# Seeding the score banks with the negated row maxima: matmuls split into half-height row tiles on the tensor engine

A Trainium2 kernel in raw Bass, reviewed for correctness before it was run.

## The reference

~~~python
import numpy as np
import jax
import jax.numpy as jnp
def _softmax(x, axis=-1):
    return jax.nn.softmax(x, axis=axis)
def _gelu(x):
    return jax.nn.gelu(x, approximate=True)
def _silu(x):
    return jax.nn.silu(x)
def _sigmoid(x):
    return jax.nn.sigmoid(x)
def _layernorm(x, axis=-1, eps=1e-05):
    m = jnp.mean(x, axis=axis, keepdims=True)
    v = jnp.var(x, axis=axis, keepdims=True)
    return (x - m) / jnp.sqrt(v + eps)
def _scatter_add(tgt, idx, src, axis=0):
    return tgt.at[idx].add(src)
def _segment_sum(src, seg, n):
    return jax.ops.segment_sum(src, seg, n)
kernel_name = 'mk_cond_seq_d1_seqx_r4_7206e9'
def setup_inputs(seed: int=0):
    np.random.seed(seed)
    _w = jnp.asarray
    def _rec_inputs():
        import jax
        import jax.numpy as jnp
        _rk = jax.random.key(seed)
        x = -0.0002928 + 1 * jax.random.normal(jax.random.fold_in(_rk, 1), (16, 256, 256), jnp.float32)
        _lenS = 256 - jax.random.randint(jax.random.fold_in(_rk, 7), (16,), 0, max(1, 256 // 4) + 1, jnp.int32)
        _lenS2 = 256 - jax.random.randint(jax.random.fold_in(_rk, 8), (16,), 0, max(1, 256 // 4) + 1, jnp.int32)
        cond_1024 = 0.000887014 + 1.03683 * jax.random.normal(jax.random.fold_in(_rk, 11), (16, 256), jnp.float32)
        return (x, cond_1024)
    x, cond_1024 = _rec_inputs()
    def _L0_cond_setup():
        import jax, jax.numpy as jnp
        import numpy as np
        B, N, D = (2, 512, 256)
        H, HD = (16, 64)
        E, DD = (8, 1024)
        EPS = 1e-05
        def _ln(x, g, b):
            m = jnp.mean(x, axis=-1, keepdims=True)
            v = jnp.var(x, axis=-1, keepdims=True)
            return (x - m) * jax.lax.rsqrt(v + EPS) * g + b
        key = jax.random.key(seed)
        ks = jax.random.split(key, 16)
        s = 0.02
        return {'x': jax.random.normal(ks[0], (B, N, D), jnp.float32), 't': jax.random.normal(ks[1], (B, 1, D), jnp.float32), 'W_ada': jax.random.normal(ks[2], (D, D), jnp.float32) * s, 'b_ada': jnp.zeros((D,), jnp.float32), 'ln1_g': jnp.ones((D,), jnp.float32), 'ln1_b': jnp.zeros((D,), jnp.float32), 'Wqkv': jax.random.normal(ks[3], (3 * H * HD, D), jnp.float32) * s, 'qn_g': jnp.ones((HD,), jnp.float32), 'qn_b': jnp.zeros((HD,), jnp.float32), 'kn_g': jnp.ones((HD,), jnp.float32), 'kn_b': jnp.zeros((HD,), jnp.float32), 'Wout': jax.random.normal(ks[4], (D, H * HD), jnp.float32) * s, 'mlp_g': jnp.ones((D,), jnp.float32), 'mlp_b': jnp.zeros((D,), jnp.float32), 'Wgate': jax.random.normal(ks[5], (E, D), jnp.float32) * s, 'fc1s': jax.random.normal(ks[6], (E, DD, D), jnp.float32) * s, 'b1s': jnp.zeros((E, DD), jnp.float32), 'fc2s': jax.random.normal(ks[7], (E, D, DD), jnp.float32) * s, 'b2s': jnp.zeros((E, D), jnp.float32)}
    _L0_cond_all = _L0_cond_setup()
    _L0_cond_in = {k: v for k, v in _L0_cond_all.items() if k in ('W_ada', 'b_ada', 'ln1_g', 'ln1_b', 'Wqkv', 'qn_g', 'qn_b', 'kn_g', 'kn_b', 'Wout', 'mlp_g', 'mlp_b', 'Wgate', 'fc1s', 'b1s', 'fc2s', 'b2s')}
    del _L0_cond_all
    return {'x': x, 'cond_1024': cond_1024, 'L0_cond_W_ada': _L0_cond_in['W_ada'], 'L0_cond_b_ada': _L0_cond_in['b_ada'], 'L0_cond_ln1_g': _L0_cond_in['ln1_g'], 'L0_cond_ln1_b': _L0_cond_in['ln1_b'], 'L0_cond_Wqkv': _L0_cond_in['Wqkv'], 'L0_cond_qn_g': _L0_cond_in['qn_g'], 'L0_cond_qn_b': _L0_cond_in['qn_b'], 'L0_cond_kn_g': _L0_cond_in['kn_g'], 'L0_cond_kn_b': _L0_cond_in['kn_b'], 'L0_cond_Wout': _L0_cond_in['Wout'], 'L0_cond_mlp_g': _L0_cond_in['mlp_g'], 'L0_cond_mlp_b': _L0_cond_in['mlp_b'], 'L0_cond_Wgate': _L0_cond_in['Wgate'], 'L0_cond_fc1s': _L0_cond_in['fc1s'], 'L0_cond_b1s': _L0_cond_in['b1s'], 'L0_cond_fc2s': _L0_cond_in['fc2s'], 'L0_cond_b2s': _L0_cond_in['b2s']}
def reference(x, cond_1024, L0_cond_W_ada, L0_cond_b_ada, L0_cond_ln1_g, L0_cond_ln1_b, L0_cond_Wqkv, L0_cond_qn_g, L0_cond_qn_b, L0_cond_kn_g, L0_cond_kn_b, L0_cond_Wout, L0_cond_mlp_g, L0_cond_mlp_b, L0_cond_Wgate, L0_cond_fc1s, L0_cond_b1s, L0_cond_fc2s, L0_cond_b2s):
    import jax
    import jax.numpy as jnp
    def _L0_cond_ref(x, t, W_ada, b_ada, ln1_g, ln1_b, Wqkv, qn_g, qn_b, kn_g, kn_b, Wout, mlp_g, mlp_b, Wgate, fc1s, b1s, fc2s, b2s):
        import jax, jax.numpy as jnp
        import numpy as np
        B, N, D = (2, 512, 256)
        H, HD = (16, 64)
        E, DD = (8, 1024)
        EPS = 1e-05
        def _ln(x, g, b):
            m = jnp.mean(x, axis=-1, keepdims=True)
            v = jnp.var(x, axis=-1, keepdims=True)
            return (x - m) * jax.lax.rsqrt(v + EPS) * g + b
        b, n, d = x.shape
        shift = jax.nn.silu(t) @ W_ada.T + b_ada
        h = _ln(x, ln1_g, ln1_b) + shift
        qkv = (h @ Wqkv.T).reshape(b, n, 3, H, HD)
        q = _ln(qkv[:, :, 0].transpose(0, 2, 1, 3), qn_g, qn_b)
        k = _ln(qkv[:, :, 1].transpose(0, 2, 1, 3), kn_g, kn_b)
        v = qkv[:, :, 2].transpose(0, 2, 1, 3)
        scores = jnp.einsum('bhnd,bhmd->bhnm', q, k) / jnp.sqrt(jnp.float32(HD))
        attn = jax.nn.softmax(scores, axis=-1)
        o = jnp.einsum('bhnm,bhmd->bhnd', attn, v)
        o = o.transpose(0, 2, 1, 3).reshape(b, n, H * HD)
        x = x + o @ Wout.T
        tok = x.reshape(-1, d)
        bs = tok.shape[0]
        gate = jax.nn.softmax(tok @ Wgate.T, axis=-1)
        k_cap = bs // E
        vals, idx = jax.lax.top_k(gate.T, k_cap)
        idx_flat = idx.T.reshape(-1)
        w = vals.T
        g = _ln(tok[idx_flat], mlp_g, mlp_b).reshape(k_cap, E, d)
        y = jnp.einsum('ked,ehd->keh', g, fc1s) + b1s
        y = jax.nn.gelu(y, approximate=True)
        y = jnp.einsum('keh,edh->ked', y, fc2s) + b2s
        y = y * w[..., None]
        tok = tok.at[idx_flat].add(y.reshape(-1, d))
        return tok.reshape(x.shape)
    x = _L0_cond_ref(x, cond_1024[:, None, :], L0_cond_W_ada, L0_cond_b_ada, L0_cond_ln1_g, L0_cond_ln1_b, L0_cond_Wqkv, L0_cond_qn_g, L0_cond_qn_b, L0_cond_kn_g, L0_cond_kn_b, L0_cond_Wout, L0_cond_mlp_g, L0_cond_mlp_b, L0_cond_Wgate, L0_cond_fc1s, L0_cond_b1s, L0_cond_fc2s, L0_cond_b2s)
    return x
_drawn_inputs = setup_inputs
def setup_inputs(seed=0):
    import zlib
    import numpy as np
    out = dict(_drawn_inputs(seed))
    spreads = {'L0_cond_b_ada': (0.0, 0.387),
     'L0_cond_ln1_g': (1.0, 0.6),
     'L0_cond_ln1_b': (0.0, 0.392),
     'L0_cond_qn_g': (1.0, 0.6),
     'L0_cond_qn_b': (0.0, 0.8),
     'L0_cond_kn_g': (1.0, 0.6),
     'L0_cond_kn_b': (0.0, 2.0),
     'L0_cond_mlp_g': (1.0, 0.6),
     'L0_cond_mlp_b': (0.0, 2.0),
     'L0_cond_b1s': (0.0, 0.8),
     'L0_cond_b2s': (0.0, 0.421)}
    factors = {}
    for name, (base, spread) in spreads.items():
        noise = np.random.default_rng([zlib.crc32(name.encode()), seed]).standard_normal(out[name].shape)
        drawn = base * np.exp(spread * noise) if base else spread * noise
        out[name] = jnp.asarray(drawn.astype(out[name].dtype))
    for name, factor in factors.items():
        out[name] = (out[name] * factor).astype(out[name].dtype)
    return out
~~~

## The kernel before

This version passed the check below.

Parts that the change does not touch are left out, as marked.

~~~python
import numpy as np
import concourse.bass as bass
from concourse import mybir
from contextlib import ExitStack
F32 = mybir.dt.float32
F32R = mybir.dt.float32r
BF16 = mybir.dt.bfloat16
I32 = mybir.dt.int32
U32 = mybir.dt.uint32
ALU = mybir.AluOpType
ACT = mybir.ActivationFunctionType
AX = mybir.AxisListType
P = 128
B, N, D = 16, 256, 256
H, HD = 16, 64
E, DD = 8, 1024
TOK = B * N
CAP = TOK // E
EPS = 1e-5
TT = N // P
DC = D // P
HC = DD // P
UNITS = H // 2
GU = UNITS // 2
GW = GU * 2 * HD
TILES = TOK // P
KT = CAP // P
ROW = D + E
BIG = 4096.0
BITS = 30
STEPS = BITS // 2
UPPER_STEPS = 7
UNROLLED = 4
FIRST_LOOPED, LAST_LOOPED = 2, B - 3
CHUNKS = {(7, 0): ("q", 0), (7, 1): ("k", 0), (0, 0): ("q", 1), (0, 1): ("k", 1), (1, 0): ("v", 0), (1, 1): ("v", 1),
          (3, 0): ("q", 0), (3, 1): ("k", 0), (4, 0): ("q", 1), (4, 1): ("k", 1), (5, 0): ("v", 0), (5, 1): ("v", 1)}
ODD_STEPS = (0, 1, 7)
# ... lines 38 to 75 left out
COUNTS = make_counts()
# ... lines 77 to 113 left out
def over_batches(eng, batch):
    batch(-1, cur=False, nxt=True, prv=False)
    batch(0, cur=True, nxt=True, prv=False)
    batch(1, cur=True, nxt=True, prv=True)
    with eng.Fori(FIRST_LOOPED, LAST_LOOPED + 1) as b:
        batch(b, cur=True, nxt=True, prv=True)
    batch(B - 2, cur=True, nxt=True, prv=True)
    batch(B - 1, cur=True, nxt=False, prv=True)
    batch(B, cur=False, nxt=False, prv=True)
def build(nc, x, condT, w_adaT, vecs, w_qkvT, w_outT, w_gateT, experts, b2s, consts, out):
    ctx = ExitStack()
    with ctx:
        place = [ctx]
        def sb(name, shape, dt=F32):
            return place[0].enter_context(nc.sbuf_tensor(name, shape, dt))
        def ps(name, shape):
            return ctx.enter_context(nc.psum_tensor(name, shape, F32))
        def sem(name):
            return ctx.enter_context(nc.semaphore(name))
        rows_dram = nc.dram_tensor("rows_dram", [TOK, ROW], F32, kind="Internal").ap()
        NV = vecs.shape[1]
        NCON = consts.shape[1]
# ... lines 136 to 144 left out
        AT = 3 * P + 33
        same_low_a = con[:, AT:AT + 8]
        same_tile = con[:, AT + 8:AT + 8 + 4 * KT]
        neg_ident = sb("neg_ident", [P, P], BF16)
        same_b = sb("same_b", [P, P], BF16)
        logit = sb("logit", [P, TILES, E])
        NH = 4 * GU * 2
# ... lines 152 to 168 left out
        bias1 = sb("bias1", [P, DC, B])
        w_hi = sb("w_hi", [P, DC, 3 * H * HD], F32R)
        w_lo = sb("w_lo", [P, DC, 3 * H * HD], F32R)
        wo_sb = sb("wo_sb", [P, UNITS, D])
        wo_hi = sb("wo_hi", [P, UNITS, D], F32R)
# ... lines 174 to 186 left out
        V = [sb(f"V{i}", [P, TT, GW]) for i in range(2)]
        ones = sb("ones", [P, HD])
        qkT = [sb(f"qkT{i}", [P, 2 * N]) for i in range(2)]
        qk_hi = [sb(f"qk_hi{i}", [P, 2 * N], F32R) for i in range(2)]
# ... lines 191 to 203 left out
        NP = 2 * P
# ... lines 205 to 225 left out
        RA, RB = 32, 16
        AK = P // RB
# ... lines 228 to 261 left out
        mx = ps("mx", [P, 1024])
        sc = ps("sc", [P, 1024])
        av = ps("av", [P, 512])
        con_in = sem("con_in")
# ... lines 266 to 379 left out
        def split_qk(w, g, c):
            return w[:, c, 0:2 * H * HD].rearrange("p (a g n) -> p g a n", a=2, g=2)[:, g, :, :]
        def three_passes(psum, l_hi, l_lo, r_hi, r_lo, first, last):
            nc.tensor.matmul(psum, l_lo, r_hi, start=first, stop=False)
            nc.tensor.matmul(psum, l_hi, r_lo, start=False, stop=False)
            return nc.tensor.matmul(psum, l_hi, r_hi, start=False, stop=last)
        fc2_bank = (sc[:, 0:D], sc[:, 512:512 + D], av[:, 0:D], pq[:, 0:D])
        def over_experts(eng, expert):
            expert(0, 0, 0)
# ... lines 389 to 412 left out
        def phase23_sync(sp):
            need = Need(sp)
            sp.wait_ge(logits_ready, 1)
            sp.dma_start(b2_sb[:, :, :].rearrange("p e d -> p (e d)"),
                         b2s.rearrange("(o e) d -> o (e d)", o=1).to_broadcast([P, E * D])).then_inc(b2_in, 16)
            def load(e, par):
                src = experts[e] if isinstance(e, int) else experts[bass.ds(e, 1)].rearrange("o p n -> p (o n)")
# ... lines 420 to 506 left out
        def phase23_tensor(pe):
            pe.wait_ge(gates_ready, 1)
            for blk in range(2):
                ins = nc.tensor.transpose(mx[:, blk * P:(blk + 1) * P],
                                          gates[:, blk * 16:(blk + 1) * 16, :].rearrange("p t e -> p (t e)"), ident)
            ins.then_inc(gates_transposed, 1)
            def totals(step):
                pe.wait_ge(counted_ready, step)
                nc.tensor.matmul(av[:, 0:3], same_b[:, :], cnt[:, :], start=True, stop=True).then_inc(totals_ready, 1)
            for step in range(UPPER_STEPS):
                totals(step + 1)
# ... lines 518 to 520 left out
            pe.wait_ge(n4_ready, 1)
            nc.tensor.matmul(av[:, 4:8], earlier_tile, n4[:, :], start=True, stop=False)
            nc.tensor.matmul(av[:, 4:8], same_expert, d4[:, :], start=False, stop=True).then_inc(firsts_ready, 1)
            pe.wait_ge(rank_ready, 1)
            for blk in range(2):
                ins = nc.tensor.transpose(mx[:, 512 + blk * P:512 + (blk + 1) * P], rank[:, blk, :], ident)
            ins.then_inc(rank_transposed, 1)
            pe.wait_ge(hot_ready, 1)
            for t in range(TILES):
                for e in range(E):
                    q = 32 * (e % 4)
                    c = t * E + e
                    ins = nc.tensor.matmul(ch[e // 4][q:q + RA, 0:2 * RB], one_a[:, :, c], val_b[:, :, :, c].rearrange("p v b -> p (v b)"),
                                           start=(t == 0), stop=(t == TILES - 1))
            ins.then_inc(lists_ready, 1)
            pe.wait_ge(index_a_ready, 1)
            for h in range(2):
                ins = nc.tensor.matmul(pq[:, h * 4 * KT:(h + 1) * 4 * KT], spread_a[:, h, :, :].rearrange("p a b -> p (a b)"), same_tile,
                                       start=True, stop=True)
            ins.then_inc(lists_spread, 1)
            for k in range(KT):
                pe.wait_ge(first_gathered[k], 16)
                for c in range(DC):
                    ins = nc.tensor.transpose(ch[c][:, k * P:(k + 1) * P], got[0][:, k, c * P:(c + 1) * P], ident)
            ins.then_inc(first_transposed, 1)
            def expert(e, pair, par):
# ... lines 547 to 551 left out
                for hc in range(HC):
                    if not (isinstance(e, int) and e == 0 and hc < 2):
                        pe.wait_ge(gelu_done, e * HC + hc - 1)
                    for c in range(DC):
                        cols = slice(hc * P, (hc + 1) * P)
                        ins = three_passes(ch[hc % 2][:, :], w1_hi[:, c, cols], w1_lo[:, c, cols], gT_hi[:, c, :], gT_lo[:, c, :],
                                           c == 0, c == DC - 1)
                    ins.then_inc(fc1_done, 1)
                if not is_last(e):
                    pe.wait_ge(gathered[1 - par], (next_pair(pair, par) + 1 - par) * (16 * KT))
                    for c in range(DC):
                        for k in range(KT):
                            ins = nc.tensor.transpose(mx[:, c * CAP + k * P:c * CAP + (k + 1) * P], got[1 - par][:, k, c * P:(c + 1) * P], ident)
                    ins.then_inc(g_transposed, 1)
                pe.wait_ge(w2_hi_ready, e + 1)
                w_lo_wait(pe, 2, e)
                for k in range(KT):
                    if not (isinstance(e, int) and e == 0):
                        pe.wait_ge(fc2_read, (e - 1) * KT + k + 1)
                    for hc in range(HC):
                        if k == 0:
                            pe.wait_ge(y_split, e * HC + hc + 1)
                        rows = slice(k * P, (k + 1) * P)
                        ins = three_passes(fc2_bank[k], yT_hi[:, hc, rows], yT_lo[:, hc, rows], w2_hi[par][:, hc, :], w2_lo[par][:, hc, :],
                                           hc == 0, hc == HC - 1)
                    ins.then_inc(fc2_done, 1)
            over_experts(pe, expert)
        def phase23_vector(dve, chain, last_rows):
            V_ = nc.vector
            thr_i = kept[:, 3:4].bitcast(I32)
            dve.wait_ge(dve_read, 2 * B)
            chain(V_.tensor_reduce(top[:, :], logit[:, :, :], AX.X, ALU.max))
            top3 = top[:, :].rearrange("p (t o) -> p t o", o=1).to_broadcast([P, TILES, E])
            V_.tensor_tensor(gates[:, :, :], logit[:, :, :], top3, ALU.subtract).then_inc(logits_ready, 1)
            dve.wait_ge(exp_done, 1)
# ... lines 587 to 590 left out
            V_.tensor_copy(tile_b[:, :].rearrange("p (t e) -> p t e", e=E),
                           tileno.rearrange("p (t o) -> p t o", o=1).to_broadcast([P, TILES, E]))
            V_.memset(d4[:, :], 0.0)
            for k in range(3):
# ... lines 595 to 599 left out
            def search_step(of, totals):
                chain(V_.tensor_tensor(trial[:, :], bits[:, :], thr_i.to_broadcast([P, 3]), ALU.bitwise_or))
                for k in range(3):
                    ins = V_.tensor_scalar(hit[:, k, :], of, trial[:, k:k + 1].bitcast(F32), 0.0, ALU.is_ge, ALU.add, accum_out=cnt[:, k:k + 1])
# ... lines 604 to 649 left out
            V_.tensor_tensor(val_b[:, 1, :, :], one_b[:, :, :],
                             tile_b[:, :].rearrange("p (o n) -> p o n", o=1).to_broadcast([P, RB, TILES * E]), ALU.mult)
            for a in range(RA):
                ins = V_.tensor_scalar(one_a[:, a, :], rank_hi_b[:, :], float(a), None, ALU.is_equal)
# ... lines 654 to 662 left out
            for h in range(2):
                ins = V_.tensor_tensor(spread_a[:, h, :, :], index_a[:, h, :].rearrange("p (o b) -> p o b", o=1).to_broadcast([P, AK, RB]),
                                       same_low_a.rearrange("p (a o) -> p a o", o=1).to_broadcast([P, AK, RB]), ALU.mult)
            ins.then_inc(index_a_ready, 1)
            dve.wait_ge(lists_spread, 1)
# ... lines 668 to 709 left out
        def times_rstd(par, c):
            r = rstd[par][:, c * 8:(c + 1) * 8].rearrange("p (h o) -> p h o", o=1).to_broadcast([P, 8, HD])
            return nc.vector.tensor_tensor(qn[par][:, c, :].rearrange("p (h d) -> p h d", d=HD),
                                     raw[:, c, :].rearrange("p (h d) -> p h d", d=HD), r, ALU.mult)
        def sync_batch(sp):
            need = Need(sp)
# ... lines 716 to 733 left out
        def _(sp):
# ... lines 735 to 739 left out
            for g in range(2):
                for c in range(DC):
                    src = w_qkvT[:, c, 0:2 * H * HD].rearrange("p (a g n) -> p g a n", a=2, g=2)[:, g, :, :]
                    sp.dma_start(raw_qk(g, c), src).then_inc(wqk_in[g][c], 16)
                if g == 0:
                    for c in range(DC):
                        sp.dma_start(raw_v(c), w_qkvT[:, c, 2 * H * HD:3 * H * HD]).then_inc(wv_in, 16)
            sp.dma_start(wo_sb[:, :, :], w_outT).then_inc(wsmall_in, 16)
            sp.dma_start(wg_sb[:, :, :], w_gateT).then_inc(wsmall_in, 16)
# ... lines 749 to 751 left out
        def _(pool):
# ... lines 753 to 772 left out
            for c in range(DC):
                pool.wait_ge(wv_hi_ready, c + 1)
                ins = nc.gpsimd.tensor_tensor(w_lo[:, c, 2 * H * HD:], raw_v(c), w_hi[:, c, 2 * H * HD:].bitcast(F32), ALU.subtract)
                ins.then_inc(w_lo_rest_ready, 1)
            for c in range(DC):
# ... lines 778 to 811 left out
        def _(act):
# ... lines 813 to 825 left out
            def weights_high(g):
# ... lines 827 to 829 left out
                if g == 0:
                    act.wait_ge(wv_in, DC * 16)
                    for c in range(DC):
                        nc.scalar.activation(w_hi[:, c, 2 * H * HD:], raw_v(c), ACT.Copy).then_inc(wv_hi_ready, 1)
            def chunk(b, hp, pos):
                key = (hp, pos)
# ... lines 836 to 848 left out
            def batch(b, cur, nxt, prv):
                for hp in range(UNITS):
# ... lines 851 to 880 left out
                    if cur:
                        need(scored, u + 1)
                        need(attended, u - 1)
                        nc.scalar.activation(prob[hp % 2][:, :], sc[:, :], ACT.Exp, scale=HD ** -0.5).then_inc(prob_ready, 1)
                    if (cur and hp > 0) or (hp == 0 and prv):
                        need(divided, u)
# ... lines 887 to 906 left out
        def _(dve):
# ... lines 908 to 911 left out
            def silu_of_condition():
# ... lines 913 to 916 left out
                dve.wait_ge(con_in, 16)
                nc.vector.tensor_scalar(neg_ident[:, :], ident, -1.0, None, ALU.mult).then_inc(consts_ready, 1)
                nc.vector.tensor_copy(same_b[:, :], same_expert).then_inc(consts_ready, 1)
            def shift():
# ... lines 921 to 925 left out
            def centre(g, c):
                w4 = raw_qk(g, c).rearrange("p a (h d) -> p (a h) d", d=HD)
                means = w_means[:, 2 * g + c, :]
                dve.wait_ge(wqk_in[g][c], 16)
                chain(nc.vector.tensor_reduce(means, w4, AX.X, ALU.add))
                chain(nc.vector.tensor_scalar(means, means, 1.0 / HD, None, ALU.mult))
                nc.vector.tensor_tensor(w4, w4, means.rearrange("p (h o) -> p h o", o=1).to_broadcast([P, 2 * GU * 2, HD]),
                                        ALU.subtract).then_inc(w_centred, 1)
            def first_low_parts():
# ... lines 935 to 952 left out
                    ins = nc.vector.tensor_scalar(xh2[:, t, :], tok[:, t, :], mv[:, 2 + t, 0:1],
                                                  rstd[0][:, NH + 2 + t:NH + 3 + t], ALU.subtract, ALU.mult)
                ins.then_inc(xh2_ready, 1)
            def normalise(b, hp):
                g = b * 2 + (1 if hp == 0 else 2)
                need(rstd_ready, through("newton", b, hp))
                need(qk_transposed, (g - 1) * GU)
                for c in range(4):
                    ins = times_rstd(1 if hp == 0 else 0, c)
                ins.then_inc(qn_ready, 1)
            def input_rows(factors):
                for t in range(TT):
                    ins = nc.vector.tensor_scalar(xh[:, t, :], x_sb[:, t, :], mv[:, t, 0:1],
                                                  factors[:, NH + t:NH + t + 1], ALU.subtract, ALU.mult)
                ins.then_inc(xh_ready, 1)
            def last_rows():
                row_stats(tok, 2)
                nc.vector.tensor_scalar(var[:, NH + 2:NH + 4], mv[:, 2:4, 1], 0.5, 0.5 * EPS, ALU.mult, ALU.add).then_inc(var_ready, 1)
                need(rstd_ready, through("newton", B - 1, 4) + 1)
                for t in range(TT):
                    ins = nc.vector.tensor_scalar(xh2[:, t, :], tok[:, t, :], mv[:, 2 + t, 0:1],
                                                  rstd[0][:, NH + 2 + t:NH + 3 + t], ALU.subtract, ALU.mult)
                ins.then_inc(xh2_ready, 1)
            def head_sums(b, hp, pos):
                name, t = CHUNKS[hp, pos]
                c = 2 * t + pos
                need(act_read, through("act", b, (hp, pos)))
                nc.vector.tensor_reduce(ssum[:, c * 8:(c + 1) * 8],
                                        sq[c % 2][:, :].rearrange("p (h d) -> p h d", d=HD), AX.X, ALU.add).then_inc(chunk_summed, 1)
            need(x_in, 16)
            row_stats(x_sb, 0)
            nc.vector.tensor_scalar(var[:, NH:NH + 2], mv[:, 0:2, 1], 0.5, 0.5 * EPS, ALU.mult, ALU.add).then_inc(var_ready, 1)
            need(rstd_ready, 1)
            input_rows(rstd[1])
            def batch(b, cur, nxt, prv):
                last_entry = isinstance(b, int) and b == B
                for hp in range(UNITS):
                    u = b * UNITS + hp
                    if hp == 1 and prv:
                        need(slot_filled, through("slot", b, (0, 2)))
                        need(xr_in, b * 16)
                        need(tok_out, (b - 1) * 16)
                        need(xh2_ready, b - 1)
                        nc.vector.tensor_tensor(tok[:, :, :].rearrange("p t d -> p (t d)"), xr_sb[:, :, :].rearrange("p t d -> p (t d)"),
                                                ch[slot_bank(b, (0, 2))][:, :], ALU.subtract).then_inc(dve_read, 1)
                    if isinstance(b, int) and b < 0 and hp == 2:
                        silu_of_condition()
                        centre(0, 0)
                        shift()
                        centre(0, 1)
                    if hp == 2 and nxt:
                        need(act_read, through("act", b, (1, 2)))
                        chain(nc.vector.tensor_copy(hT_hi[:, :, :], hT[:, :, :]))
                        nc.vector.tensor_tensor(hT_lo[:, :, :], hT[:, :, :], hT_hi[:, :, :].bitcast(F32), ALU.subtract).then_inc(hT_split, 1)
                    if isinstance(b, int) and b < 0 and hp == 2:
                        first_low_parts()
                    if isinstance(b, int) and b < 0 and hp in (3, 4):
                        centre(1, hp - 3)
                    if (cur and hp > 0) or (hp == 0 and prv):
                        need(o_split, u - 2)
                        need(inverse_ready, u)
                        o = oT[(hp - 1) % 2]
                        nc.vector.tensor_tensor(av[:, N:2 * N], av[:, N:2 * N], rec[:, :], ALU.mult).then_inc(error_done, 1)
                        nc.vector.tensor_tensor(o_raw[:, :], av[:, 0:N], rec[:, :], ALU.mult).then_inc(rough_done, 1)
                        need(error_done, u)
                        need(rough_done, u)
                        nc.vector.scalar_tensor_tensor(o[:, :], av[:, N:2 * N], 2.0, o_raw[:, :], ALU.subtract, ALU.mult).then_inc(divided, 1)
                    if hp == 3 and has_second(b):
                        need(x_in, (b + 3) * 16)
                        row_stats(x_sb, 0)
                    if hp in (0, 3, 4, 7) and (cur if hp < 2 else nxt):
                        head_sums(b, hp, 0)
                    if hp == 6 and prv:
                        need(slot_filled, through("slot", b, (6, 1)))
                        dst = (logit[:, (b - 1) * TT:b * TT, :].rearrange("p t e -> p (t e)") if isinstance(b, int)
                               else logit[:, :, :].rearrange("p t e -> p (t e)")[:, bass.ds((b - 1) * TT * E, TT * E)])
                        nc.vector.tensor_copy(dst, ch[slot_bank(b, (6, 1))][:, 0:TT * E]).then_inc(dve_read, 1)
                    if (cur and nxt) or (cur and hp < UNITS - 1) or (nxt and hp == UNITS - 1):
                        need(pre_scored, u + 2)
                        need(scored, u)
                        nc.vector.tensor_reduce(m[(hp + 1) % 2][:, :], mx[:, :].rearrange("p (a j) -> p a j", a=4),
                                                AX.X, ALU.max).then_inc(max_ready, 1)
                    if hp in (0, 3, 4, 7) and (cur if hp < 2 else nxt):
                        head_sums(b, hp, 1)
                    if hp == 5 and nxt:
                        normalise(b, 4)
                    if hp == 6 and prv and not last_entry:
                        token_rows(b)
                    if hp == 6 and has_second(b):
                        need(rstd_ready, through("newton", b, 4))
                        if cur:
                            need(slot_filled, through("slot", b, (1, 2)))
                        else:
                            need(slot_filled, through("slot", -1, (1, 2)))
                        input_rows(rstd[0])
                    if hp == 2 and prv and not last_entry:
                        need(dve_read, through("dve", b, (0, 2)))
                        row_stats(tok, 2)
                    if (hp == 0 and cur) or (hp == 4 and (nxt or prv) and not last_entry):
                        need(rstd_ready, through("newton", b, hp) - 1)
                        if hp == 4:
                            nc.vector.tensor_scalar(var[:, NH:NH + 4], mv[:, :, 1], 0.5, 0.5 * EPS, ALU.mult, ALU.add)
                        if cur if hp == 0 else nxt:
                            need(chunk_summed, through("chunk", b, (hp, 1)))
                        ins = nc.vector.tensor_scalar(var[:, 0:NH], ssum[:, :], 0.5 / HD, 0.5 * EPS, ALU.mult, ALU.add)
                        ins.then_inc(var_ready, 1)
                    if hp == 0 and cur:
                        normalise(b, 0)
            per = 5
            def counted(b, cur, nxt, prv):
                before = chain.n
                if not isinstance(b, int):
                    chain.base = (b - FIRST_LOOPED) * per
                batch(b, cur, nxt, prv)
                if not isinstance(b, int):
                    assert chain.n - before == per, chain.n - before
                    chain.base = per * (LAST_LOOPED - FIRST_LOOPED)
            over_batches(dve, counted)
            phase23_vector(dve, chain, last_rows)
        @block.tensor
        def _(pe):
            need = Need(pe)
            pe.wait_ge(cond_in, 48)
            pe.wait_ge(silu_ready, 1)
            for mc in range(DC):
                for c in range(DC):
                    ins = nc.tensor.matmul(av[:, mc * B:(mc + 1) * B], wada_sb[:, c, mc * P:(mc + 1) * P], silu[:, c, :],
                                           start=(c == 0), stop=(c == DC - 1))
            ins.then_inc(shift_done, 1)
            pe.wait_ge(consts_ready, 2)
            def take_bank(b, key):
                free = bank_free(b, key)
                if free:
                    need(free_sem[free[0]], free[1])
                return ch[slot_bank(b, key)]
            def chunk(b, hp, pos):
                bank = take_bank(b, (hp, pos))
                name, t = CHUNKS[hp, pos]
                if pos == 0:
                    need(hT_split, b + 1 if hp < 2 else b + 2)
                if isinstance(b, int) and b < 0 and pos == 0:
                    if hp == 3:
                        need(w_lo_first_ready, DC)
                    if hp == 5:
                        need(w_lo_rest_ready, DC)
                    if hp == 7:
                        need(w_lo_rest_ready, 2 * DC)
                col = "qkv".index(name) * H * HD + (GW if hp in ODD_STEPS else 0)
                for c in range(DC):
                    ins = three_passes(bank[:, :], hT_hi[:, c, t * P:(t + 1) * P], hT_lo[:, c, t * P:(t + 1) * P],
                                       w_hi[:, c, col:col + GW], w_lo[:, c, col:col + GW], c == 0, c == DC - 1)
                ins.then_inc(slot_filled, 1)
            def transposed(bank, rows):
                for c in range(DC):
                    for t in range(TT):
                        ins = nc.tensor.transpose(bank[:, c * N + t * P:c * N + (t + 1) * P], rows[:, t, c * P:(c + 1) * P], ident)
                ins.then_inc(slot_filled, 1)
            def batch(b, cur, nxt, prv):
                for hp in range(UNITS):
                    u = b * UNITS + hp
                    ahead = (cur and nxt) or (cur and hp < UNITS - 1) or (nxt and hp == UNITS - 1)
                    npar = (hp + 1) % 2
                    live = (hp, 0) in CHUNKS and (cur if hp < 2 else nxt)
                    if ahead:
                        gpar, i = ((hp + 1) // GU) % 2, (hp + 1) % GU
                        need(qn_ready, b * 2 + (hp + 1) // GU + 1)
                        need(qk_evacuated, u + 1)
                        for c, at in ((0, 0), (2, 1), (1, 2), (3, 3)):
                            ins = nc.tensor.transpose(pq[:, at * P:(at + 1) * P], qn[gpar][:, c, i * P:(i + 1) * P], ident)
                        ins.then_inc(qk_transposed, 1)
                    if live:
                        chunk(b, hp, 0)
                    if hp == 6 and prv:
                        bank = take_bank(b, (6, 0))
                        need(dve_read, through("dve", b, (0, 2)))
                        transposed(bank, tok)
                    if (cur and hp > 0) or (hp == 0 and prv):
                        need(prob_ready, u)
                        need(divided, u - 1)
                        i = (hp - 1) % GU
                        gpar = ((hp - 1) // GU) % 2
                        if i == 0:
                            need(act_read, through("act", b, (1, 1)) if hp == 5 else through("act", b, (0, 0)) - 1)
                            if isinstance(b, int) and b == 0:
                                need(ones_ready, 2)
                        for jt in range(TT):
                            for hh in range(2):
                                at = hh * TT * N + jt * N
                                nc.tensor.matmul(av[hh * HD:(hh + 1) * HD, 0:N], V[gpar][:, jt, i * P + hh * HD:i * P + (hh + 1) * HD],
                                                 prob[(hp - 1) % 2][:, at:at + N], start=(jt == 0), stop=(jt == TT - 1))
                        need(prob_summed, u)
                        for hh in range(2):
                            ins = nc.tensor.matmul(av[hh * HD:(hh + 1) * HD, N:2 * N], ones[:, :], prob_sum[(hp - 1) % 2][:, hh, :],
                                                   start=True, stop=True)
                        ins.then_inc(attended, 1)
                    if cur:
                        need(prob_ready, u)
                        need(max_ready, u + 1)
                        need(lo_ready, u + 1)
                        par = hp % 2
                        for hh in range(2):
                            both = sc[:, hh * TT * N:(hh + 1) * TT * N].rearrange("p (j i n) -> p j i n", j=TT, i=TT)
                            for it in range(TT):
                                nc.tensor.matmul(both[:, :, it, :], m[par][:, hh * TT + it:hh * TT + it + 1].to_broadcast([P, P]),
                                                 neg_ident[:, :].rearrange("p (o n) -> p o n", o=1).to_broadcast([P, TT, P]),
                                                 start=(it == 0), stop=False)
                        for jt in range(TT):
                            keys = slice(N + jt * P, N + (jt + 1) * P)
                            for k_part, q_part in ((qk_lo, qk_hi), (qk_hi, qk_lo), (qk_hi, qk_hi)):
                                for hh in range(2):
                                    rows = slice(hh * HD, (hh + 1) * HD)
                                    at = hh * TT * N + jt * N
                                    ins = nc.tensor.matmul(sc[:, at:at + N], k_part[par][rows, keys], q_part[par][rows, 0:N], start=False,
                                                           stop=(k_part is qk_hi and q_part is qk_hi and jt == TT - 1))
                        ins.then_inc(scored, 1)
                    if ahead:
                        need(hi_ready, u + 2)
                        need(max_ready, u + 1)
                        for it in range(TT):
                            for hh in range(2):
                                rows = slice(hh * HD, (hh + 1) * HD)
                                at = (hh * TT + it) * N
                                ins = nc.tensor.matmul(mx[:, at:at + N], qk_hi[npar][rows, it * P:(it + 1) * P], qk_hi[npar][rows, N:2 * N],
                                                       start=True, stop=True)
                        ins.then_inc(pre_scored, 1)
                    if live:
                        chunk(b, hp, 1)
                    if hp == 1 and nxt:
                        bank = take_bank(b, (1, 2))
                        need(xh_ready, b + 2)
                        transposed(bank, xh)
                    if hp == 6 and prv:
                        bank = take_bank(b, (6, 1))
                        need(act_read, through("act", b, (6, 0)))
                        for t in range(TT):
                            for c in range(DC):
                                ins = nc.tensor.matmul(bank[:, t * E:(t + 1) * E], tokT[:, c, t * P:(t + 1) * P], wg_sb[:, c, :],
                                                       start=(c == 0), stop=(c == DC - 1))
                        ins.then_inc(slot_filled, 1)
                    if hp == 0 and prv:
                        bank = take_bank(b, (0, 2))
                        need(o_split, u - 1)
                        if isinstance(b, int) and b == 1:
                            need(wo_ready, 2 * UNITS)
                        for t in range(TT):
                            for pair in range(UNITS):
                                if t == 0 and pair == UNITS - 1:
                                    need(o_split, u)
                                ins = three_passes(bank[:, t * D:(t + 1) * D], o_hi[:, pair, t * P:(t + 1) * P], o_lo[:, pair, t * P:(t + 1) * P],
                                                   wo_hi[:, pair, :], wo_lo[:, pair, :], pair == 0, pair == UNITS - 1)
                        ins.then_inc(slot_filled, 1)
            over_batches(pe, batch)
            phase23_tensor(pe)
def kernel(**inputs):
    import concourse.bacc as bacc
    from concourse.bass_utils import run_bass_kernel_spmd
    a = {k.removeprefix("L0_cond_"): np.asarray(v) for k, v in inputs.items()}
    def by_partition(w):
        return np.ascontiguousarray(w.reshape(-1, P, w.shape[-1]).transpose(1, 0, 2))
    def columns(v):
        return v.reshape(-1, P).T
    twice = lambda v: np.concatenate([v, v])[:, None]
    vecs = np.concatenate([columns(a["ln1_g"]), columns(a["ln1_b"]), columns(a["b_ada"]), columns(a["mlp_g"]), columns(a["mlp_b"]),
                           twice(a["qn_g"]), twice(a["qn_b"]), twice(a["kn_g"]), twice(a["kn_b"])], axis=1)
    fc1 = a["fc1s"].transpose(0, 2, 1).reshape(E, DC, P, DD).transpose(0, 2, 1, 3).reshape(E, P, DC * DD)
    fc2 = a["fc2s"].transpose(0, 2, 1).reshape(E, HC, P, D).transpose(0, 2, 1, 3).reshape(E, P, HC * D)
    b1 = a["b1s"].reshape(E, HC, P).transpose(0, 2, 1)
    p = np.arange(P)
    same = (p[:, None] % E == p[None, :] % E)
    consts = np.concatenate([np.eye(P), same, same & (p[:, None] < p[None, :]),
                             np.broadcast_to(np.arange(32), (P, 32)), p[:, None],
                             p[:, None] % 8 == np.arange(8), p[:, None] // 8 == np.arange(4 * KT)], axis=1).astype(np.float32)
    arrays = {
        "x": a["x"],
        "condT": by_partition(a["cond_1024"].T),
        "w_adaT": by_partition(a["W_ada"].T),
        "vecs": np.ascontiguousarray(vecs),
        "w_qkvT": by_partition(a["Wqkv"].T),
        "w_outT": by_partition(a["Wout"].T),
        "w_gateT": by_partition(a["Wgate"].T),
        "experts": np.ascontiguousarray(np.concatenate([fc1, fc2, b1], axis=2)),
        "b2s": a["b2s"],
        "consts": consts,
    }
    nc = bacc.Bacc("TRN2", target_bir_lowering=False, num_devices=1)
    aps = [nc.dram_tensor(k, v.shape, F32, kind="ExternalInput").ap() for k, v in arrays.items()]
    out = nc.dram_tensor("out", (B, N, D), F32, kind="ExternalOutput").ap()
    build(nc, *aps, out)
    r = run_bass_kernel_spmd(nc, [arrays], core_ids=[0])
    return r.results[0]["out"]
~~~

## The change

Before the score products of each head pair accumulate in `sc`, the tensor engine seeds both banks with minus the row maximum of each query, through a product of a broadcast `m` column and `neg_ident`. Only one 64-row half of the identity contributes to any 64 query columns, so the change contracts over that half alone. Each old matmul becomes two 64-row matmuls with half the columns. The loop order alternates the banks, so that neighbouring matmuls use different PSUM banks, and the two matmuls of each `swap` use different halves of the array and can overlap.

~~~diff
--- before.py
+++ after.py
@@ -1149,14 +1149,17 @@
                         need(prob_ready, u)
                         need(max_ready, u + 1)
                         need(lo_ready, u + 1)
                         par = hp % 2
-                        for hh in range(2):
-                            both = sc[:, hh * TT * N:(hh + 1) * TT * N].rearrange("p (j i n) -> p j i n", j=TT, i=TT)
-                            for it in range(TT):
-                                nc.tensor.matmul(both[:, :, it, :], m[par][:, hh * TT + it:hh * TT + it + 1].to_broadcast([P, P]),
-                                                 neg_ident[:, :].rearrange("p (o n) -> p o n", o=1).to_broadcast([P, TT, P]),
-                                                 start=(it == 0), stop=False)
+                        for it in range(TT):
+                            for swap in range(2):
+                                for hh in range(2):
+                                    half = hh ^ swap
+                                    own = slice(half * HD, (half + 1) * HD)
+                                    both = sc[:, hh * TT * N:(hh + 1) * TT * N].rearrange("p (j i n) -> p j i n", j=TT, i=TT)
+                                    nc.tensor.matmul(both[:, :, it, own], m[par][own, hh * TT + it:hh * TT + it + 1].to_broadcast([HD, P]),
+                                                     neg_ident[own, own].rearrange("p (o n) -> p o n", o=1).to_broadcast([HD, TT, HD]),
+                                                     start=(it == 0 and swap == 0), stop=False)
                         for jt in range(TT):
                             keys = slice(N + jt * P, N + (jt + 1) * P)
                             for k_part, q_part in ((qk_lo, qk_hi), (qk_hi, qk_lo), (qk_hi, qk_hi)):
                                 for hh in range(2):
~~~

## The check

The check is the build for the chip, then a run in the instruction-level simulator with its race detector on. The run must end, and the outputs must be finite and agree with the reference within bounds. The ways it can end:

A. it passes
B. a data race: two accesses to the same memory (SBUF, PSUM or DRAM) that nothing orders, a PSUM bank conflict among them
C. a semaphore race: a wait that different increments can meet, or an increment or clear that is not ordered with a wait and can change what the wait sees
D. deadlock or hang: instructions wait on each other for ever, whether the build finds the cycle, the simulator stops, or the run times out
E. NaN or inf turns up in an output or on the way
F. wrong values: finite, but they differ from the reference by more than the check allows
G. a read of memory that was never written or still holds another tile's data, or an access out of bounds
H. the build refuses the kernel: no space, an operand or instruction that the hardware rules do not allow, or a check of the builder such as low-precision accumulation
I. the chip stops the program with an error

## The review, before the run

**Algebra.** The old product gave `out[k, j, n] = -m[n, col]` for 128 queries. The new one contracts rows `own` of `m[par]` with `neg_ident[own, own]`, giving `-m[half*64 + n, col]` in columns `both[:, :, it, own]`. The dropped terms were products with zeros. The column index `hh * TT + it` is unchanged, so the seed values are the same.

**Coverage.** For fixed `hh`, `half = hh ^ swap` takes both 0 and 1. Two values of `it`, two of `swap`, two of `j` and 64 columns make 512 columns, the whole bank, each written once.

**Start flags.** Each `hh` is 512 fp32 columns, one 2 KiB bank. The only starts are at `it == 0 and swap == 0`, one per bank, and they are the first matmuls issued in their banks. Output M is 128, so all four quadrants have their bits cleared. The Trainium skill's PSUM page says that later matmuls without the flag overwrite where bits are clear. The other three seeds per bank therefore overwrite, and the score products then add. The old code relied on the same rule for `it == 1`. `stop` still falls on the last score product of each bank.

**Row tiles sharing a bank: the place that deserves the least trust.** Before, a 64-row matmul in `sc` always paired rows `hh` with bank `hh`. Now both row halves write both banks, with no semaphore between them. The PSUM page warns that writes from different row tiles into one bank and quadrant can collide. The issue order, as (row half, bank), is:
- it=0: (0,0) (1,1) (1,0) (0,1)
- it=1: (0,0) (1,1) (1,0) (0,1)
- first score products: (0,0) (1,1)

Each adjacent pair that uses different row halves also uses different banks. Adjacent matmuls on the same row half serialise on that half. The third matmul (half 1, bank 0) must follow the second, on its own half. The second starts after the first and has the same length, and the TensorE page says matmuls start and end in program order. The first write to bank 0 is therefore over before the third begins.

At the hand-over, the first score product (half 0, bank 0) waits for the last seed on half 0. That seed starts after the seed (half 1, bank 0) and has equal length. The second score product (half 1, bank 1) starts later still. Overlap in one bank is excluded, provided the checker honours in-order matmuls. A checker that orders matmuls only through shared row groups would report a conflict here.

**Other engines.** Reuse of `sc` after the Exp read is still held by `need(prob_ready, u)`, and reading `m` by `need(max_ready, u + 1)`. The vector engine rewrites `m[(hp + 1) % 2]` only after `need(scored, u)`. `scored` is raised by the last score matmul, behind all the seeds. `neg_ident` is constant after `consts_ready`.

**Counts.** The seeds carry no increments. `scored` still rises once per unit, in unrolled and looped batches alike, so no wait changes.

**Operands.** Stationary is [64, 128], moving is [64, 2, 64] and output is [128, 2, 64]. Both inputs start at the same partition, 0 or 64, as the existing `k_part[par][rows, keys]` and `q_part[par][rows, 0:N]` do. The output starts at partition 0. Dtypes are as before. The zero-step broadcast of an `m` column was already accepted. All indices stay inside 128 rows and the 512-column half.

**Uninitialised reads and numerics.** `m` is fully written by the reduction over `mx`. Every seed column is written before a product adds to it. Multiplying by -1 is exact, so the softmax shift is unchanged.

Chances: A 0.75, B 0.15, C 0.01, D 0.01, E 0.01, F 0.03, G 0.01, H 0.02, I 0.01.

Forecast: A

## The result

The version failed with a data race.

~~~text
PsumBankConflict: PSUM bank conflict (core 0): PE WRITE(sc) and the earlier PE WRITE(sc) both use PSUM bank 5, partitions 0-31, and nothing orders them: the earlier instruction is PE instruction #75 and engine PE is only synchronized with PE instructions through #58. PSUM collision: two Tensor Engine matmuls from different row tiles (stationary operands at SBUF partitions 0 and 64, tiling mode 64x128) write the same PSUM bank quadrant (partitions 0-127 and 0-127) without ordering. The PE array runs different row tiles of one tiling mode concurrently; on trn2 this is NRT error 1004 (PSUM_COLLISION) at 4 or more fp32 columns per matmul and silently wrong sums at 1-2 columns. Order the two with a semaphore wait, or put them on different banks. (neuron-cc's scheduler fences such pairs, in a pass concourse does not run; Tile serializes the accesses to each PSUM bank.)
Prior Instruction I-4157 :  PE Matmult wait:S[lo_ready]>=1 out=[dt.float32@sc_set:[[1024, 128], [256, 2], [1, 64]]] in=[dt.bfloat16@neg_ident_set:[[128, 64], [0, 2], [1, 64]], dt.bfloat16@m0_set:[[4, 64], [0, 128]]] start_tensor_calc=True stop_tensor_calc=False tile_size=(64, 128) tile_position=(0, 0) 
Current Instruction I-4159 :  PE Matmult out=[dt.float32@sc_set+64:[[1024, 128], [256, 2], [1, 64]]] in=[dt.bfloat16@neg_ident_set+8256:[[128, 64], [0, 2], [1, 64]], dt.bfloat16@m0_set+256:[[4, 64], [0, 128]]] start_tensor_calc=False stop_tensor_calc=False tile_size=(64, 128) tile_position=(64, 0) 
~~~

## Why

The new loops send two row tiles of the array into one PSUM bank with nothing between them that waits. A 64-row contraction makes each seed a 64x128 tile. The line `half = hh ^ swap` picks the row tile (partitions 0 or 64), while `hh` alone picks the bank of `sc`. For a fixed `hh`, `swap` therefore sends both row tiles into the same bank.

The issue order within one unit, counted from the loops, begins like this:

1. it=0, swap=0, hh=0: rows 0-63, first `sc` bank, columns 0-63 and 256-319, `start` true.
2. it=0, swap=0, hh=1: rows 64-127, second bank.
3. it=0, swap=1, hh=0: rows 64-127, first bank, columns 64-127 and 320-383.

The tool's two instructions are the first and the third.
- I-4157 has `neg_ident_set` and `m0_set` at offset 0, `start_tensor_calc=True` and `tile_position=(0, 0)`. Its wait `S[lo_ready]>=1` fits `need(lo_ready, u + 1)` at u = 0.
- I-4159 has `m0_set+256`, which is row 64 of a four-column tensor, and `neg_ident_set+8256`, which is 64*128 + 64. Its output is `sc_set+64` and its position is `tile_position=(64, 0)`.

The columns are disjoint, but the bank (5) and the partitions are the same. The tool says that PE is "only synchronized with PE instructions through #58", while the earlier write is PE instruction #75. The matmul between the two does not count as an ordering.

This pair is only the first of several. Row halves in the first bank run 0, 1, 0, 1 through the seeds and then 0 for the score products. In the second bank they run 1, 0, 1, 0 and then 1. That is four changes of row tile per bank and eight per unit, none of them behind a wait.

The earlier version had no such pair. Its seeds contracted over all 128 rows, and its 64-row score products used rows `hh` only for bank `hh`. That version passed, so full-height seeds beside one row tile per bank are accepted.

No repair is shown. The smallest one the evidence supports is to put the removed seed loops back. That gives the version that passed, and it cures the fault, because neither `sc` bank then receives two 64-row tiles.

A form that keeps the half-height seeds is not run:
- Issue every `swap == 1` seed first, for both `it`, with `start` on the first of them in each bank.
- Let the last of those seeds on each row tile raise a new semaphore, and let PE wait for both.
- Then issue the `swap == 0` seeds and the score products. Bank `hh` sees only row tile `hh` from there to the end of the unit.

Within a unit that leaves one change of row tile per bank, and the wait orders it. The change back in the next unit comes after `need(prob_ready, u)`, which follows the Exp's read of the finished scores. The wait's target has to follow the unit number through the looped batches as well. Swapping loops without a wait cannot help, since each bank needs seeds from both halves.

The algebra, the coverage of the bank and the semaphore counts have nothing to do with the failure. The run stopped before the results were compared, so it does not show that the seed values are right. Whether the half-height seeds would be faster is also not shown.

## On a chip

It may. The PSUM page of the Trainium skill records that two TensorE writes from different row tiles of one tiling mode into one bank and quadrant raise error 1004 at four or more fp32 columns, and each seed here writes 128. Nothing shown measures this exact order, with one matmul of the later row tile in between, so it is not settled that these two would overlap on every run.

## The review in hindsight

The review found the right place and the right mechanism, and even listed the pair that failed, but chose A and gave B 0.15. The step that went wrong is: "The first write to bank 0 is therefore over before the third begins."

That step turns an order of issue into an end of writing. It assumed that sharing a row half with the second matmul holds the third back until the first has finished writing. The TensorE page that it leaned on also says that the drain of one matmul overlaps the fill of the next. A matmul may therefore start on a row half while earlier results are still on their way to PSUM. The margin in the argument was one start offset, and nothing gave the time from each row tile to PSUM.

The review also cited the collision warning and then argued around it with timing. The same page leaves the ordering of row tiles in one bank to software, and the review itself noted "no semaphore between them". `half = hh ^ swap` beside `sc[:, hh * TT * N:(hh + 1) * TT * N]`, with no wait in the loop, was enough to forecast B.

The condition "provided the checker honours in-order matmuls" was the open question, and no line of code closed it.

## What to carry to other kernels

When a matmul is cut to fewer contraction rows, list for every PSUM bank and quadrant which row tiles now write it. If one bank and quadrant sees more than one row tile of the same tiling mode, there must be a semaphore wait that covers the earlier tile's last matmul, or an explicit drain, at each change, or the matmuls must be rearranged so that this no longer holds: different banks or quadrants, or one row tile per bank, as with the full-height seeds here. Disjoint columns, issue order, and a matmul on another bank in between do not count as ordering between row tiles. Check the hand-over to the matmuls that accumulate next in the bank as well.
